# A change to a kernel

A Trainium2 kernel in raw Bass. Each change is traced through the code before it is run; then its result is given, and at the end why.

## The inputs

From the reference program:

~~~python
kernel_name = 'mk_adaln_d2_jaxref_r8_f47d68'
~~~

The reference program's inputs, by name, type and shape:

~~~text
L0_attn_x: float32 [8, 512, 128]
L0_attn_w_in: float32 [256, 128]
L0_attn_b_in: float32 [256]
L0_attn_w_out: float32 [128, 128]
L0_attn_b_out: float32 [128]
L0_attn_m_in_w: float32 [512, 128]
L0_attn_conv_w: float32 [256, 1, 4]
L0_attn_conv_b: float32 [256]
L0_attn_xproj_w: float32 [40, 256]
L0_attn_dt_w: float32 [256, 8]
L0_attn_dt_b: float32 [256]
L0_attn_A_log: float32 [256, 16]
L0_attn_Dp: float32 [256]
L0_attn_m_out_w: float32 [128, 256]
L0_ffn_wg: float32 [128, 8]
L0_ffn_W1: float32 [8, 128, 512]
L0_ffn_b1: float32 [8, 512]
L0_ffn_W2: float32 [8, 512, 128]
L0_ffn_b2: float32 [8, 128]
L0_c: float32 [8, 128]
L0_wmod: float32 [128, 768]
L1_attn_W_qkv: float32 [384, 128]
L1_attn_W_o: float32 [128, 128]
L1_ffn_router_weight: float32 [16, 128]
L1_ffn_e_bias: float32 [16]
L1_ffn_gate_w: float32 [16, 64, 128]
L1_ffn_up_w: float32 [16, 64, 128]
L1_ffn_down_w: float32 [16, 128, 64]
L1_ffn_sh_gate_w: float32 [128, 128]
L1_ffn_sh_up_w: float32 [128, 128]
L1_ffn_sh_down_w: float32 [128, 128]
L1_c: float32 [8, 128]
L1_wmod: float32 [128, 768]
~~~

## The kernel

This version passes the check below. Parts that the changes do not touch are left out, as marked.

~~~python
from contextlib import ExitStack
import concourse.bass as bass
from concourse import mybir
F32 = mybir.dt.float32
BF16 = mybir.dt.bfloat16
U32 = mybir.dt.uint32
ALU = mybir.AluOpType
ACT = mybir.ActivationFunctionType
AX = mybir.AxisListType
ds = bass.ds
P = 128
B = 8
T = 512
N = B * T
NT = N // P
# ... lines 16 to 20 left out
UNITS = 2 * B
XW = T + PAD
EPS = 1e-5
PACK1 = dict(ident=P, center=P, mean=P, eps=1, pick=32, c0=B, c1=B, wmod0=6 * P, wmod1=6 * P,
# ... lines 25 to 32 left out
OFF1, WIDTH1 = offsets(PACK1)
# ... lines 34 to 48 left out
RC = E1 * I1 // P
FC = RC + 1
ROUTED_SCALE = 2.5
PACK4 = dict(router=E1, e_bias=E1, ramp16=E1, before=GROUPS * GROUPS, spread=RC * P, gate_w=FC * P, up_w=FC * P, down_w=FC * P)
OFF4, WIDTH4 = offsets(PACK4)
def setup_stage(nc, x, slots, pack1, W, xT, mod, convW, negA, sel, identb):
    w = lambda name: W[:, OFF1[name][0]:OFF1[name][1]]
    with ExitStack() as ctx:
        sb = lambda name, shape, dt=F32: ctx.enter_context(nc.sbuf_tensor(name, shape, dt))
        sem = lambda name: ctx.enter_context(nc.semaphore(name))
        xtok = sb("xtok", [P, NT, P])
        zeros = sb("zeros", [P, SLOT_TILES * P])
        silu_c = sb("silu_c", [P, 2 * B])
        gsign = sb("gsign", [P, 2, 2, B])
        gabs = sb("gabs", [P, 2, 2, B])
        xps = [ctx.enter_context(nc.psum_tensor(f"xps{i}", [P, 4 * P], F32)) for i in range(2)]
        mps = ctx.enter_context(nc.psum_tensor("mps", [P, 2 * 6 * B], F32))
        w_loaded, x_loaded = sem("w_loaded"), sem("x_loaded")
        xps_ready, xT_ready, silu_ready = sem("xps_ready"), sem("xT_ready"), sem("silu_ready")
        mps_ready, mod_step, conv_step, prepared = sem("mps_ready"), sem("mod_step"), sem("conv_step"), sem("prepared")
        zeroed = sem("zeroed")
        with nc.Block() as block:
            @block.sync
            def _(sp):
                sp.dma_start(W[:, :], pack1).then_inc(w_loaded, 16)
                sp.dma_start(xtok[:, :, :], x.rearrange("(n p) d -> p n d", p=P)).then_inc(x_loaded, 16)
            @block.tensor
            def _(pe):
                pe.wait_ge(w_loaded, 16)
                pe.wait_ge(x_loaded, 16)
                for i in range(NT // 4):
                    if i >= 2:
                        pe.wait_ge(xT_ready, i - 1)
                    for k in range(4):
                        last = nc.tensor.transpose(xps[i % 2][:, k * P:(k + 1) * P], xtok[:, 4 * i + k, :], w("ident"))
                    last.then_inc(xps_ready, 1)
                pe.wait_ge(silu_ready, 1)
                for layer in range(2):
                    wm = w(f"wmod{layer}")
                    for j in range(6):
                        col = (layer * 6 + j) * B
                        last = nc.tensor.matmul(mps[:, col:col + B], wm[:, j * P:(j + 1) * P],
                                                silu_c[:, layer * B:(layer + 1) * B], start=True, stop=True)
                last.then_inc(mps_ready, 1)
            @block.scalar
            def _(act):
                act.wait_ge(w_loaded, 16)
                nc.scalar.activation(silu_c[:, :], W[:, OFF1["c0"][0]:OFF1["c1"][1]], ACT.Silu).then_inc(silu_ready, 1)
                nc.scalar.activation(negA[:, :], w("a_log"), ACT.Exp).then_inc(prepared, 1)
                act.wait_ge(prepared, 1)
                nc.scalar.mul(negA[:, :], negA[:, :], -1.0).then_inc(prepared, 1)
                nc.scalar.copy(identb[:, :], w("ident")).then_inc(prepared, 1)
            @block.vector
            def _(dve):
                for i in range(NT // 4):
                    dve.wait_ge(xps_ready, i + 1)
                    nc.vector.tensor_copy(xT[:, i * 4 * P:(i + 1) * 4 * P], xps[i % 2][:, :]).then_inc(xT_ready, 1)
                dve.wait_ge(mps_ready, 1)
                nc.vector.tensor_copy(mod[:, :, :, :], mps[:, :].rearrange("p (l j b) -> p l j b", l=2, j=6)).then_inc(mod_step, 1)
                dve.wait_ge(mod_step, 1)
                scales = mod[:, :, :, :].rearrange("p l (h j) b -> p l h j b", h=2)
                for layer in range(2):
                    nc.vector.tensor_scalar(scales[:, layer, :, 1, :], scales[:, layer, :, 1, :], 1.0, None, ALU.add).then_inc(mod_step, 1)
                    gate = scales[:, layer, :, 2, :]
                    nc.vector.tensor_scalar(gsign[:, layer], gate, 0.0, 2.0, ALU.is_ge, ALU.mult).then_inc(mod_step, 1)
                    nc.vector.scalar_tensor_tensor(gabs[:, layer], gate, -1.0, gate, ALU.mult, ALU.max).then_inc(mod_step, 1)
                    dve.wait_ge(mod_step, 5 * layer + 4)
                    nc.vector.tensor_scalar(gabs[:, layer], gabs[:, layer], 0.25, None, ALU.max).then_inc(mod_step, 1)
                    dve.wait_ge(mod_step, 5 * layer + 5)
                    nc.vector.scalar_tensor_tensor(gate, gsign[:, layer], -1.0, gabs[:, layer], ALU.add, ALU.mult).then_inc(mod_step, 1)
            @block.gpsimd
            def _(pool):
                nc.gpsimd.memset(zeros[:, :], 0.0).then_inc(conv_step, 1)
                pool.wait_ge(conv_step, 1)
                pool.dma_start(slots[0:SLOT_TILES * P, :].rearrange("(p n) d -> p (n d)", p=P), zeros[:, :]).then_inc(zeroed, 16)
                pool.wait_ge(w_loaded, 16)
                for k in range(KC):
                    nc.gpsimd.tensor_tensor(convW[:, k, :], W[:, OFF1["m_in"][0]:OFF1["m_in"][0] + NCH * P],
                                            w("conv_w")[:, k * NCH * P:(k + 1) * NCH * P], ALU.mult).then_inc(conv_step, 1)
                nc.gpsimd.tensor_copy(sel[:, :, :], w("pick")[0:96, :].unsqueeze(2).to_broadcast([96, 32, P])).then_inc(conv_step, 1)
# ... lines 129 to 180 stand in the diff
        ps = [ctx.enter_context(nc.psum_tensor(f"xp_ps{i}", [P, T], F32)) for i in range(4)]
        sem = lambda name: ctx.enter_context(nc.semaphore(name))
        xp_ps_ready, xp_done, pad_done = sem("xp_ps_ready"), sem("xp_done"), sem("pad_done")
        with nc.Block() as block:
            @block.tensor
            def _(pe):
                with pe.Fori(0, B // 2) as i:
                    for k in range(4):
                        pe.wait_ge(xp_done, 4 * i + k + 1)
                        nc.tensor.matmul(ps[k][:, :], w("w_in")[:, (k % 2) * P:(k % 2 + 1) * P],
                                         hT[:, ds((2 * i + k // 2) * T, T)], start=True, stop=True).then_inc(xp_ps_ready, 1)
            @block.scalar
            def _(act):
                act.sem_inc(xp_done, 4)
                with act.Fori(0, B // 2) as i:
                    for k in range(4):
                        act.wait_ge(xp_ps_ready, 4 * i + k + 1)
                        src = ps[k][:, :] if k % 2 == 0 else ps[k][:, ::-1]
                        nc.scalar.activation(XP[:, ds((4 * i + k + 1) * XW + PAD, T)], src, ACT.Identity,
                                             bias=w("b_in")[:, k % 2:k % 2 + 1]).then_inc(xp_done, 1)
            @block.gpsimd
            def _(pool):
                nc.gpsimd.memset(XP[:, :].rearrange("p (u t) -> p u t", t=XW)[:, :, 0:PAD], 0.0).then_inc(pad_done, 1)
def mamba_stage(nc, W, XP, convW, negA, sel):
    w = lambda name: W[:, OFF1[name][0]:OFF1[name][1]]
    with ExitStack() as ctx:
        sb = lambda name, shape, dt=F32: ctx.enter_context(nc.sbuf_tensor(name, shape, dt))
        ps = lambda name: ctx.enter_context(nc.psum_tensor(name, [P, T], F32))
        sem = lambda name: ctx.enter_context(nc.semaphore(name))
        pre = sb("pre", [P, 4 * T])
        UZ = [sb(f"UZ{i}", [P, 4 * T]) for i in range(2)]
        xd = sb("xd", [P, T])
        ST = [sb(f"ST{i}", [96, T], BF16) for i in range(2)]
        r1 = sb("r1", [96, T])
        m1 = sb("m1", [96, T], BF16)
        xdt = sb("xdt", [P, NCH * T])
        ab = sb("ab", [P, NCH * T])
        DT = [sb(f"DT{i}", [P, NCH * T]) for i in range(2)]
        DU = [sb(f"DU{i}", [P, NCH * T]) for i in range(2)]
        CS = [sb(f"CS{i}", [P, T]) for i in range(4)]
        DA = [sb(f"DA{i}", [P, NCH * T]) for i in range(4)]
        DB = [sb(f"DB{i}", [P, NCH * T]) for i in range(2)]
        H = [sb(f"H{i}", [P, T]) for i in range(8)]
        PR = [sb(f"PR{i}", [P, T]) for i in range(8)]
        YZ = sb("YZ", [P, NCH * T])
        psB = [ps("psB0"), ps("psB1")]
        psC = [ps("psC0"), ps("psC1")]
        psY = [ps("psY0"), ps("psY1")]
        banks = [ps("pp0"), ps("pp1")]
        B_ready, C_ready, Y_done, pp_ready = sem("B_ready"), sem("C_ready"), sem("Y_done"), sem("pp_ready")
        pp_copied, silu_done, softplus_step, cs_ready, dA_ready = (
            sem("pp_copied"), sem("silu_done"), sem("softplus_step"), sem("cs_ready"), sem("dA_ready"))
        mult_done, scan_done, dt_ready, du_ready, fin_step, fin_done = (
            sem("mult_done"), sem("scan_done"), sem("dt_ready"), sem("du_ready"), sem("fin_step"), sem("fin_done"))
        prod_ready, rest_ready, split_step = sem("prod_ready"), sem("rest_ready"), sem("split_step")
        chunk = lambda t, c: t[:, c * T:(c + 1) * T]
        ORDER = (1, 2, 0, 3, 4, 5, 6, 7)
        place = lambda u, k: 0 if isinstance(u, int) and u == UNITS - 1 else ORDER.index(k)
        used = lambda u, k: 8 * u + 7 + place(u, k)
        bank = lambda u, k: banks[(k - 1 if u is None else 7 + place(u, k)) % 2]
        STEPS = {3: (1, 2), 5: (0,), 6: (3,), 7: (4,), 10: (5,), 11: (6,), 12: (7,)}
        def pe_step(pe, k, u, v, pv):
            pp = bank(u, k)
            if u is not None or k > 2:
                pe.wait_ge(pp_copied, (used(u, k) if u is not None else k - 1) - 1)
            if k == 0:
                pe.wait_ge(fin_done, u + 1)
                for c in range(NCH):
                    last = nc.tensor.matmul(pp[:, :], w("m_out")[:, c * P:(c + 1) * P], chunk(YZ, c), start=c == 0, stop=c == NCH - 1)
            elif k in (1, 2):
                for tap in range(KC):
                    last = nc.tensor.matmul(pp[:, :], convW[:, tap, (k - 1) * P:k * P], XP[:, ds((v + 1) * XW + tap, T)],
                                            start=tap == 0, stop=tap == KC - 1)
            elif k in (3, 4):
                last = nc.tensor.matmul(pp[:, :], w("m_in")[:, (k - 1) * P:k * P], XP[:, ds((v + 1) * XW + PAD, T)], start=True, stop=True)
            elif k == 5:
                pe.wait_ge(silu_done, v + 1)
                for c in range(NCH):
                    last = nc.tensor.matmul(pp[0:104, :], w("xproj")[:, c * 104:(c + 1) * 104], chunk(UZ[pv], c), start=c == 0, stop=c == NCH - 1)
            else:
# ... lines 261 to 271 left out
        def pe_turn(pe, u, p, more):
            for j in range(3, NS + 3):
# ... lines 274 to 282 left out
                for c in range(NCH):
# ... lines 284 to 287 left out
                    nc.tensor.matmul(psY[c][:, :], w("ident"), PR[n % 8][:, :],
                                     start=j == 3, stop=j == NS + 2).then_inc(Y_done, 1)
        def act_step(act, k, u, v, pv):
            pp = bank(u, k)
            act.wait_ge(pp_ready, used(u, k) + 1 if u is not None else k)
            if k == 0:
                nc.scalar.copy(XP[:, ds(u * XW + PAD, T)], pp[:, ::-1] if pv else pp[:, :]).then_inc(pp_copied, 1)
            elif k <= 4:
                if u is not None:
                    act.wait_ge(silu_done, v)
                if k <= 2:
                    nc.scalar.activation(chunk(pre, k - 1), pp[:, :], ACT.Identity, bias=w("conv_b")[:, k - 1:k]).then_inc(pp_copied, 1)
                else:
                    nc.scalar.activation(chunk(pre, k - 1), pp[:, :], ACT.Identity).then_inc(pp_copied, 1)
# ... lines 302 to 306 left out
            else:
                if u is not None:
                    act.wait_ge(dt_ready, v)
                nc.scalar.activation(chunk(xdt, k - 6), pp[:, :], ACT.Identity, bias=w("dt_b")[:, k - 6:k - 5]).then_inc(pp_copied, 1)
# ... lines 311 to 315 left out
            if k == 7:
# ... lines 317 to 319 left out
                nc.scalar.activation(ab[:, :], ab[:, :], ACT.Exp, scale=-1.0).then_inc(softplus_step, 1)
                act.wait_ge(softplus_step, 3 * v + 2)
                nc.scalar.activation(ab[:, :], ab[:, :], ACT.Ln, bias=1.0).then_inc(softplus_step, 1)
# ... lines 323 to 340 left out
        def act_da(act, g, s, p, first):
            for c in range(NCH):
                if not first:
                    act.wait_ge(scan_done, 2 * g + c - 7)
                nc.scalar.activation(chunk(DA[s % 4], c), chunk(DT[p], c), ACT.Exp, scale=negA[:, c * NS + s:c * NS + s + 1]).then_inc(dA_ready, 1)
        def dve_state(dve, g, s, p, first):
# ... lines 347 to 349 left out
            nc.vector.tensor_tensor(DB[s % 2][:, :].rearrange("p (c t) -> p c t", c=NCH),
                                    DU[p][:, :].rearrange("p (c t) -> p c t", c=NCH),
                                    psB[s % 2][:, :].unsqueeze(1).to_broadcast([P, NCH, T]), ALU.mult).then_inc(mult_done, 1)
            for c in range(NCH):
# ... lines 354 to 357 left out
                nc.vector.tensor_tensor_scan(H[(2 * s + c) % 8][:, :], chunk(DA[s % 4], c), chunk(DB[s % 2], c), 0.0,
                                             ALU.mult, ALU.add).then_inc(scan_done, 1)
        def dve_dt(dve, v, pv):
# ... lines 361 to 363 left out
            nc.vector.tensor_tensor(DU[pv][:, :], DT[pv][:, :], UZ[pv][:, 0:NCH * T], ALU.mult).then_inc(du_ready, 1)
        def dve_turn(dve, u, p, more):
# ... lines 366 to 378 left out
            for c in range(NCH):
                nc.vector.scalar_tensor_tensor(chunk(YZ, c), chunk(UZ[p], c), w("d_skip")[:, c:c + 1], psY[c][:, :],
                                               ALU.mult, ALU.add).then_inc(fin_step, 1)
            dve.wait_ge(fin_step, 2 * u + 4)
            nc.vector.tensor_tensor(YZ[:, :], YZ[:, :], UZ[p][:, NCH * T:], ALU.mult).then_inc(fin_done, 1)
        def pool_state(pool, g, s):
            for c in range(NCH):
# ... lines 386 to 390 left out
                nc.gpsimd.tensor_tensor(PR[(2 * s + c) % 8][:, :], H[(2 * s + c) % 8][:, :], CS[s % 4][:, :], ALU.mult).then_inc(prod_ready, 1)
        def pool_split_rest(pool, v, pv, copied):
            pool.wait_ge(pp_copied, copied)
# ... lines 394 to 408 left out
        with nc.Block() as block:
            @block.tensor
            def _(pe):
                pe.sem_inc(Y_done, 8)
# ... lines 413 to 417 left out
                with pe.Fori(0, B - 1) as i:
# ... lines 419 to 428 left out
            def _(act):
# ... lines 430 to 436 left out
                with act.Fori(0, B - 1) as i:
# ... lines 438 to 444 left out
            def _(dve):
                dve.sem_inc(fin_step, 2)
# ... lines 447 to 452 left out
                with dve.Fori(0, B - 1) as i:
# ... lines 454 to 458 left out
            def _(pool):
                pool.sem_inc(prod_ready, 8)
# ... lines 461 to 463 left out
                with pool.Fori(0, B - 1) as i:
# ... lines 465 to 468 left out
def mamba_outputs_stage(nc, W, XP, xT, gate):
    w = lambda name: W[:, OFF1[name][0]:OFF1[name][1]]
    with ExitStack() as ctx:
        ps = [ctx.enter_context(nc.psum_tensor(f"wo_ps{i}", [P, T], F32)) for i in range(2)]
        gated = [ctx.enter_context(nc.sbuf_tensor(f"wo_gated{i}", [P, T], F32)) for i in range(2)]
        sem = lambda name: ctx.enter_context(nc.semaphore(name))
        wo_ready, gated_ready, res_done = sem("wo_ready"), sem("gated_ready"), sem("res_done")
        with nc.Block() as block:
            @block.tensor
            def _(pe):
                with pe.Fori(0, B // 2) as i:
                    for u in range(2):
                        b = 2 * i + u
                        pe.wait_ge(gated_ready, b + 1)
                        nc.tensor.matmul(ps[u][:, :], w("w_out"), XP[:, ds((2 * b + 1) * XW + PAD, T)], start=True, stop=False)
                        nc.tensor.matmul(ps[u][:, :], w("w_out"), XP[:, ds((2 * b + 2) * XW + PAD, T)], start=False, stop=True).then_inc(wo_ready, 1)
            @block.vector
            def _(dve):
                dve.sem_inc(gated_ready, 2)
                with dve.Fori(0, B // 2) as i:
                    for u in range(2):
# ... lines 490 to 492 left out
                        nc.vector.tensor_scalar(gated[u][:, :], ps[u][:, :], w("b_out"), gate(b), ALU.add, ALU.mult).then_inc(gated_ready, 1)
            @block.gpsimd
            def _(pool):
                pool.sem_inc(res_done, 2)
                with pool.Fori(0, B // 2) as i:
                    for u in range(2):
                        b = 2 * i + u
                        pool.wait_ge(gated_ready, b + 3)
                        nc.gpsimd.tensor_tensor(xT[:, ds(b * T, T)], xT[:, ds(b * T, T)], gated[u][:, :], ALU.add).then_inc(res_done, 1)
def route_stage(nc, W, W2, pack2, hT, slots, cw, gather_at):
    w = lambda name: W2[:, OFF2[name][0]:OFF2[name][1]]
    with ExitStack() as ctx:
        sb = lambda name, shape, dt=F32: ctx.enter_context(nc.sbuf_tensor(name, shape, dt))
        sem = lambda name: ctx.enter_context(nc.semaphore(name))
# ... lines 507 to 513 left out
        psL = ctx.enter_context(nc.psum_tensor("psL", [P, NT, E0], F32))
        psP = ctx.enter_context(nc.psum_tensor("psP", [P, NT, E0], F32))
        psN = ctx.enter_context(nc.psum_tensor("psN", [P, NT, E0], F32))
        tps = [ctx.enter_context(nc.psum_tensor(f"tps{i}", [P, 4, P], F32)) for i in range(2)]
# ... lines 518 to 520 left out
        wide = lambda t: t[:, :].unsqueeze(2).to_broadcast([P, NT, E0])
        with nc.Block() as block:
# ... lines 523 to 526 left out
            def _(pe):
                pe.wait_ge(loaded, 16)
                for t in range(NT):
                    last = nc.tensor.matmul(psL[:, t, :], hT[:, t * P:(t + 1) * P], w("wg"), start=True, stop=True)
                last.then_inc(logits_ready, 1)
                for i in range(NT // 4):
                    if i >= 2:
                        pe.wait_ge(htok_ready, i - 1)
                    for k in range(4):
                        t = 4 * i + k
                        last = nc.tensor.transpose(tps[i % 2][:, k, :], hT[:, t * P:(t + 1) * P], W[:, 0:P])
# ... lines 538 to 550 left out
            def _(dve):
# ... lines 552 to 562 left out
                then(v.reciprocal(sm[:, :], sm[:, :]))
                then(v.tensor_tensor(sc[:, :, :], ex[:, :, :], wide(sm), ALU.mult))
                then(v.tensor_reduce(top[:, :], sc[:, :, :], AX.X, ALU.max))
                then(v.tensor_tensor(key[:, :, :], sc[:, :, :], wide(top), ALU.is_ge))
                then(v.tensor_tensor(key[:, :, :], key[:, :, :], w("ramp").unsqueeze(1).to_broadcast([P, NT, E0]), ALU.mult))
# ... lines 568 to 571 left out
                then(v.tensor_tensor_scan(incl[:, :, :].rearrange("p e t -> p (e t)"), w("not_first"),
                                          tot[:, :, :].rearrange("p e t -> p (e t)"), 0.0, ALU.mult, ALU.add))
                then(v.tensor_tensor(incl[:, :, :], incl[:, :, :], tot[:, :, :], ALU.subtract))
                then(v.tensor_tensor(pos[:, :, :], psP[:, :, :], incl[:, :, :].rearrange("p e t -> p t e"), ALU.add))
                then(v.tensor_tensor(pos[:, :, :], pos[:, :, :], oh[:, :, :], ALU.mult))
                then(v.tensor_reduce(rank[:, :], pos[:, :, :], AX.X, ALU.add))
                then(v.tensor_scalar(ok[:, :], rank[:, :], float(CAP), None, ALU.is_le))
                then(v.tensor_tensor(cw[:, :], top[:, :], ok[:, :], ALU.mult))
                then(v.tensor_scalar(slot[:, :], m8[:, :], float(-CAP), float(E0 * CAP - 1), ALU.mult, ALU.add))
                then(v.tensor_tensor(slot[:, :], slot[:, :], rank[:, :], ALU.add))
                then(v.tensor_tensor(send[:, :], slot[:, :], w("overflow"), ALU.subtract))
                then(v.tensor_tensor(send[:, :], send[:, :], ok[:, :], ALU.mult))
# ... lines 584 to 595 left out
def experts_stage(nc, W, W2, slots, results, w1, b1, w2):
# ... lines 597 to 599 left out
    with ExitStack() as ctx:
        sb = lambda name, shape, dt=F32: ctx.enter_context(nc.sbuf_tensor(name, shape, dt))
        sem = lambda name: ctx.enter_context(nc.semaphore(name))
# ... lines 603 to 609 left out
        tps = [ctx.enter_context(nc.psum_tensor(f"stp{i}", [P, 4, P], F32)) for i in range(2)]
        psH = [ctx.enter_context(nc.psum_tensor(f"psH{i}", [P, HALF], F32)) for i in range(4)]
        psO = [ctx.enter_context(nc.psum_tensor(f"psO{i}", [P, P], F32)) for i in range(2)]
# ... lines 613 to 620 left out
        with nc.Block() as block:
            @block.sync
            def _(sp):
                for i in range(4):
                    sp.dma_start(stok[:, cuts[i]:cuts[i + 1], :], src[:, cuts[i]:cuts[i + 1], :]).then_inc(s_loaded[i], 16)
                with sp.Fori(0, E0 // 2) as i:
                    for q in range(2):
                        e = 2 * i + q
                        sp.wait_ge(O_ready, RT * e + RT)
                        sp.dma_start(W1R[q][:, :], w1[ds(e * P, P), :]).then_inc(w_loaded[q], 16)
                        sp.dma_start(B1R[q][:, :], b1[ds(e * P, P), :]).then_inc(w_loaded[q], 16)
                        sp.dma_start(W2R[q][:, :, :], w2[ds(e * F0, F0), :].rearrange("(c p) d -> p c d", p=P)).then_inc(w_loaded[q], 16)
            @block.tensor
            def _(pe):
                pe.sem_inc(O_ready, 2 * RT)
                pe.sem_inc(H_ready, 8)
                for g, tiles in enumerate(groups):
# ... lines 638 to 641 left out
                    for k, t in enumerate(tiles):
                        if t in cuts:
                            pe.wait_ge(s_loaded[cuts.index(t)], 16)
                        last = nc.tensor.transpose(tps[g % 2][:, k, :], stok[:, t, :], W[:, 0:P])
                    last.then_inc(tps_ready, 1)
                pe.wait_ge(sT_ready, len(groups))
                with pe.Fori(0, E0 // 2) as i:
                    for q in range(2):
                        pe.wait_ge(w_loaded[q], 48 * i + 48)
                        for n, (at, wide) in enumerate(parts):
                            for f in range(NF):
                                k = 16 * i + 8 * q + 4 * n + f
                                pe.wait_ge(hs_ready, k + 1)
                                nc.tensor.matmul(psH[f][:, 0:wide], W1R[q][:, f * P:(f + 1) * P],
                                                 sT[:, ds((2 * i + q) * CAP + at, wide)], start=True, stop=True).then_inc(H_ready, 1)
# ... lines 657 to 666 left out
            def _(act):
                act.sem_inc(hs_ready, 4)
                with act.Fori(0, E0 // 2) as i:
                    for q in range(2):
                        act.wait_ge(O_ready, RT * (2 * i + q) + RT)
                        for n, (at, wide) in enumerate(parts):
                            for f in range(NF):
                                act.wait_ge(H_ready, 16 * i + 8 * q + 4 * n + f + 9)
                                nc.scalar.activation(hs[q][:, f, at:at + wide], psH[f][:, 0:wide], ACT.Gelu,
                                                     bias=B1R[q][:, f:f + 1]).then_inc(hs_ready, 1)
            @block.vector
            def _(dve):
# ... lines 679 to 682 left out
                dve.sem_inc(yt_ready, 2)
                with dve.Fori(0, E0 // 2) as i:
                    for q in range(2):
                        for r in range(RT):
                            rows = min(ROWS, CAP - r * ROWS)
                            dve.wait_ge(O_ready, RT * (2 * i + q) + r + 1 + 2 * RT)
                            nc.vector.tensor_tensor(yt[0:rows, ds(((2 * i + q) * RT + r) * P, P)], psO[r % 2][0:rows, :],
                                                    w("b2")[0:rows, ds((2 * i + q) * P, P)], ALU.add).then_inc(yt_ready, 1)
            @block.gpsimd
            def _(pool):
                with pool.Fori(0, E0 // 2) as i:
                    for q in range(2):
                        pool.wait_ge(yt_ready, RT * (2 * i + q + 1) + 2)
                        full = (RT - 1) * ROWS
                        pool.dma_start(results[ds((2 * i + q) * CAP, full), :].rearrange("(r p) d -> p r d", p=ROWS),
                                       yt[0:ROWS, ds((2 * i + q) * RT * P, (RT - 1) * P)].rearrange("p (r d) -> p r d", d=P)).then_inc(stored, 16)
                        pool.dma_start(results[ds((2 * i + q) * CAP + full, CAP - full), :],
                                       yt[0:CAP - full, ds(((2 * i + q) * RT + RT - 1) * P, P)]).then_inc(stored, 16)
                pool.wait_ge(stored, 32 * E0)
def combine_stage(nc, W, results, cw, gather_at, xT, gate):
    with ExitStack() as ctx:
        sb = lambda name, shape, dt=F32: ctx.enter_context(nc.sbuf_tensor(name, shape, dt))
        sem = lambda name: ctx.enter_context(nc.semaphore(name))
        gtok, scaled = sb("gtok", [P, NT, P]), sb("scaled", [P, NT, P])
        ps = [ctx.enter_context(nc.psum_tensor(f"gps{i}", [P, 4 * P], F32)) for i in range(2)]
        gathered = [sem(f"gathered{i}") for i in range(NT // 4)]
        scaled_ready, ps_ready, res_done = sem("scaled_ready"), sem("gps_ready"), sem("g_res_done")
        with nc.Block() as block:
# ... lines 711 to 716 left out
            def _(act):
                for t in range(NT):
                    if t % 4 == 0:
                        act.wait_ge(gathered[t // 4], 64)
                    nc.scalar.activation(scaled[:, t, :], gtok[:, t, :], ACT.Copy, scale=cw[:, t:t + 1]).then_inc(scaled_ready, 1)
            @block.tensor
            def _(pe):
                for i in range(NT // 4):
# ... lines 725 to 727 left out
                    for k in range(4):
                        last = nc.tensor.transpose(ps[i % 2][:, k * P:(k + 1) * P], scaled[:, 4 * i + k, :], W[:, 0:P])
                    last.then_inc(ps_ready, 1)
            @block.vector
            def _(dve):
                for i in range(NT // 4):
                    dve.wait_ge(ps_ready, i + 1)
                    x = xT[:, i * T:(i + 1) * T]
                    nc.vector.scalar_tensor_tensor(x, ps[i % 2][:, :], gate(i), x, ALU.mult, ALU.add).then_inc(res_done, 1)
def attention_stage(nc, W, pack3, scratch, m_scratch, hT, xT, identb, gate):
    w = lambda name: W3[:, OFF3[name][0]:OFF3[name][1]]
    ident = W[:, 0:P]
# ... lines 740 to 744 left out
    with ExitStack() as ctx:
        sb = lambda name, shape, dt=F32: ctx.enter_context(nc.sbuf_tensor("a_" + name, shape, dt))
        ps = lambda name: ctx.enter_context(nc.psum_tensor("a_" + name, [P, T], F32))
        sem = lambda name: ctx.enter_context(nc.semaphore("a_" + name))
# ... lines 749 to 763 left out
        psM = [ps("psM0"), ps("psM1")]
        psS = [ps(f"psS{i}") for i in range(4)]
        psO, mb = ps("psO"), ps("mb")
# ... lines 767 to 794 left out
        def turns(eng, body):
            with eng.Fori(0, 3) as i:
# ... lines 797 to 802 left out
        def pe_use(pe, name, n, t2, p1):
            if n is not None:
                pe.wait_ge(mb_used, n)
            if name[0] in "qk":
                last = nc.tensor.matmul(mb[:, :], w("w" + name), hT[:, ds(t2 * T, T)], start=True, stop=True)
# ... lines 808 to 810 left out
            elif name[0] == "G":
                for j in range(QT):
                    last = nc.tensor.transpose(mb[:, j * P:(j + 1) * P], OT[int(name[1]) % 2][:, j * P:(j + 1) * P], ident)
# ... lines 814 to 817 left out
            elif name == "F":
                for j in range(QT):
                    last = nc.tensor.transpose(mb[:, j * P:(j + 1) * P], OTK[:, j, :], ident)
# ... lines 821 to 899 left out
        def act_exps(act, t, p, k):
            for u in range(5):
# ... lines 902 to 907 left out
                nc.scalar.activation(PT[k % 2][u][:, :], psS[(5 * k + u) % 4][:, :], ACT.Exp, scale=DK ** -0.5).then_inc(E_done, 1)
# ... lines 909 to 915 left out
        def act_turn(act, c):
            for slot in range(1, 9):
# ... lines 918 to 921 left out
                if slot == 2 and c.more_m:
                    act.wait_ge(mb_ready, 9 if isinstance(c.t, int) and c.t == 0 else v_used(c.t))
                    nc.scalar.copy(HB[:, :], hT[:, ds((c.t + 1) * T, T)]).then_inc(hb_ready, 1)
# ... lines 925 to 940 left out
        def dve_maxima(dve, n0, t1, half, a, b):
# ... lines 942 to 947 left out
            if b == NG:
# ... lines 949 to 952 left out
                v.tensor_scalar(NR[:, :, :], MX[:, :, hs], -1.0, None, ALU.mult).then_inc(m_step, 1)
# ... lines 954 to 961 left out
        def dve_use(dve, name, n, t, t2, p1):
            dve.wait_ge(mb_ready, n + 1)
            v = nc.vector
            if name[0] in "qk":
# ... lines 966 to 970 left out
                v.tensor_tensor((TB if swap else TA)[:, :], mb[:, :], w("sin" if swap else "cos"), ALU.mult).then_inc(mb_used, 1)
            elif name == "V":
                v.tensor_copy(VA[p1][:, :, :, 0:DK], mb[:, :].rearrange("p (i h r) -> p i h r", i=QT, r=DK)).then_inc(mb_used, 1)
            elif name[0] == "G":
                g = int(name[1])
                o = mb[:, :].rearrange("p (j c r) -> p j c r", j=QT, c=4)
                v.reciprocal(rec[:, :, :], o[:, :, :, DK]).then_inc(x_done, 1)
                dve.wait_ge(x_done, 5 * t + g + 1)
                v.tensor_tensor(OTK[:, :, 32 * g:32 * g + 32].rearrange("p j (c r) -> p j c r", c=4), o[:, :, :, 0:DK],
                                rec[:, :, :].unsqueeze(3).to_broadcast([P, QT, 4, DK]), ALU.mult).then_inc(mb_used, 1)
# ... lines 981 to 988 left out
            else:
                x = xT[:, ds(t * T, T)]
                v.scalar_tensor_tensor(x, mb[:, :], gate(t), x, ALU.mult, ALU.add).then_inc(mb_used, 1)
        def dve_turn(dve, c):
# ... lines 993 to 1003 left out
            for name in TAIL:
                use(name)
                if name == "G3":
                    dve.sem_inc(x_done, 1)
# ... lines 1008 to 1037 left out
        with nc.Block() as block:
# ... lines 1039 to 1079 left out
            def _(act):
# ... lines 1081 to 1083 left out
                nc.scalar.copy(HB[:, :], hT[:, 0:T]).then_inc(hb_ready, 1)
# ... lines 1085 to 1117 left out
def group_route_stage(nc, W4, pack4, hT, identb, spread, cT):
    w = lambda name: W4[:, OFF4[name][0]:OFF4[name][1]]
    with ExitStack() as ctx:
        sb = lambda name, shape, dt=F32: ctx.enter_context(nc.sbuf_tensor("g_" + name, shape, dt))
        sem = lambda name: ctx.enter_context(nc.semaphore("g_" + name))
# ... lines 1123 to 1129 left out
        psL = ctx.enter_context(nc.psum_tensor("g_psL", [P, NT, E1], F32))
        cps = [ctx.enter_context(nc.psum_tensor(f"g_cps{i}", [48, T], BF16)) for i in range(2)]
        loaded, logits_ready, scores_ready, step, cps_ready, cT_ready, spread_ready = (
            sem(n) for n in ("loaded", "logits_ready", "scores_ready", "step", "cps_ready", "cT_ready", "spread_ready"))
        experts = lambda t: t[:, :].unsqueeze(2).to_broadcast([P, NT, E1])
        STEPS = 51
        with nc.Block() as block:
# ... lines 1137 to 1140 left out
            def _(pe):
                pe.wait_ge(loaded, 16)
                for t in range(NT):
                    last = nc.tensor.matmul(psL[:, t, :], hT[:, t * P:(t + 1) * P], w("router"), start=True, stop=True)
# ... lines 1145 to 1163 left out
            def _(dve):
# ... lines 1165 to 1172 left out
                then(v.tensor_tensor(sc[:, :, :], scores[:, :, :], w("e_bias").unsqueeze(1).to_broadcast([P, NT, E1]), ALU.add))
# ... lines 1174 to 1183 left out
                own = gs[:, :, :].unsqueeze(3).to_broadcast(shape)
                other = gs[:, :, :].unsqueeze(2).to_broadcast(shape)
# ... lines 1186 to 1188 left out
                then(v.tensor_tensor(ge[:, :, :, :], ge[:, :, :, :], lower.unsqueeze(1).to_broadcast(shape), ALU.mult))
# ... lines 1190 to 1192 left out
                then(v.tensor_tensor(masked[:, :, :].rearrange("p t (g e) -> p t g e", g=GROUPS), g4,
                                     grank[:, :, :].unsqueeze(3).to_broadcast([P, NT, GROUPS, E1 // GROUPS]), ALU.mult))
                for k in range(TOP_K):
                    then(v.tensor_reduce(best[:, :], masked[:, :, :], AX.X, ALU.max))
                    then(v.tensor_tensor(key[:, :, :], masked[:, :, :], experts(best), ALU.is_ge))
                    then(v.tensor_tensor(key[:, :, :], key[:, :, :], w("ramp16").unsqueeze(1).to_broadcast([P, NT, E1]), ALU.mult))
                    then(v.tensor_reduce(m[:, :], key[:, :, :], AX.X, ALU.max))
                    if k == 0:
                        then(v.tensor_tensor(chosen[:, :, :], key[:, :, :], experts(m), ALU.is_equal))
                        then(v.scalar_tensor_tensor(masked[:, :, :], chosen[:, :, :], -3e38, masked[:, :, :], ALU.mult, ALU.add))
                    else:
                        then(v.tensor_tensor(oh[:, :, :], key[:, :, :], experts(m), ALU.is_equal))
                        then(v.tensor_tensor(chosen[:, :, :], chosen[:, :, :], oh[:, :, :], ALU.add))
                        if k < TOP_K - 1:
                            then(v.scalar_tensor_tensor(masked[:, :, :], oh[:, :, :], -3e38, masked[:, :, :], ALU.mult, ALU.add))
                then(v.tensor_tensor(chosen[:, :, :], chosen[:, :, :], scores[:, :, :], ALU.mult))
                then(v.tensor_reduce(m[:, :], chosen[:, :, :], AX.X, ALU.add))
                then(v.tensor_scalar(m[:, :], m[:, :], 1e-20, None, ALU.add))
                then(v.reciprocal(m[:, :], m[:, :]))
                then(v.tensor_tensor(chosen[:, :, :], chosen[:, :, :], experts(m), ALU.mult))
                then(v.tensor_scalar(chosen[:, :, :], chosen[:, :, :], ROUTED_SCALE, None, ALU.mult))
# ... lines 1214 to 1217 left out
def group_experts_stage(nc, W4, hT, spread, cT, xT, gate):
    w = lambda name: W4[:, OFF4[name][0]:OFF4[name][1]]
    with ExitStack() as ctx:
        sb = lambda name, n: [ctx.enter_context(nc.sbuf_tensor(f"f_{name}{i}", [P, T], F32)) for i in range(n)]
        ps = lambda name, n: [ctx.enter_context(nc.psum_tensor(f"f_{name}{i}", [P, T], F32)) for i in range(n)]
        sem = lambda name: ctx.enter_context(nc.semaphore("f_" + name))
        SG, HU, HC = sb("SG", 2), sb("HU", 2), sb("HC", 3)
        psG, psU, psC, psY = ps("psG", 2), ps("psU", 2), ps("psC", 2), ps("psY", 2)
# ... lines 1226 to 1228 left out
        with nc.Block() as block:
            @block.tensor
            def _(pe):
                pe.sem_inc(D_done, 3)
                with pe.Fori(0, B // 2) as i:
                    for q in range(2):
                        b = 2 * i + q
                        h = hT[:, ds(b * T, T)]
                        for c in range(FC + LAG):
# ... lines 1238 to 1245 left out
                            if c < RC:
                                nc.tensor.matmul(psC[c % 2][:, :], spread[:, c * P:(c + 1) * P], cT[:, ds(b * T, T)], start=True, stop=True).then_inc(C_ready, 1)
# ... lines 1248 to 1255 left out
            def _(act):
                act.sem_inc(SG_ready, 2)
                with act.Fori(0, B // 2) as i:
# ... lines 1259 to 1265 left out
            def _(dve):
                dve.sem_inc(HU_ready, 2)
                dve.sem_inc(HC_ready, 2)
                dve.sem_inc(x_done, 2)
                with dve.Fori(0, B // 2) as i:
                    for q in range(2):
                        b = 2 * i + q
                        for c in range(FC):
# ... lines 1274 to 1277 left out
                            nc.vector.tensor_tensor(HU[r][:, :], SG[r][:, :], psU[r][:, :], ALU.mult).then_inc(HU_ready, 1)
                            dve.wait_ge(HU_ready, n + 3)
                            dve.wait_ge(D_done, n + 1)
                            if c < RC:
                                dve.wait_ge(C_ready, RC * b + c + 1)
                                nc.vector.tensor_tensor(HC[(FC * q + c) % 3][:, :], HU[r][:, :], psC[c % 2][:, :], ALU.mult).then_inc(HC_ready, 1)
# ... lines 1284 to 1286 left out
                        x = xT[:, ds(b * T, T)]
                        nc.vector.scalar_tensor_tensor(x, psY[q][:, :], gate(b), x, ALU.mult, ALU.add).then_inc(x_done, 1)
def output_stage(nc, W, xT, out):
    w = lambda name: W[:, OFF1[name][0]:OFF1[name][1]]
    with ExitStack() as ctx:
        ps = [ctx.enter_context(nc.psum_tensor(f"out_ps{i}", [P, 4 * P], F32)) for i in range(2)]
        tok = ctx.enter_context(nc.sbuf_tensor("out_tok", [P, NT, P], F32))
        sem = lambda name: ctx.enter_context(nc.semaphore(name))
        out_ps_ready, tok_ready, stored = sem("out_ps_ready"), sem("tok_ready"), sem("stored")
        o = out.rearrange("(n p) d -> p n d", p=P)
        with nc.Block() as block:
            @block.tensor
            def _(pe):
                for i in range(NT // 4):
                    if i >= 2:
                        pe.wait_ge(tok_ready, i - 1)
                    for k in range(4):
                        t = 4 * i + k
                        last = nc.tensor.transpose(ps[i % 2][:, k * P:(k + 1) * P], xT[:, t * P:(t + 1) * P], w("ident"))
                    last.then_inc(out_ps_ready, 1)
            @block.vector
            def _(dve):
                for i in range(NT // 4):
                    dve.wait_ge(out_ps_ready, i + 1)
                    nc.vector.tensor_copy(tok[:, 4 * i:4 * i + 4, :], ps[i % 2][:, :].rearrange("p (k d) -> p k d", k=4)).then_inc(tok_ready, 1)
# ... lines 1312 to 1317 left out
def program(nc, ins, out):
    with ExitStack() as ctx:
        sb = lambda name, shape, dt=F32: ctx.enter_context(nc.sbuf_tensor(name, shape, dt))
        W = sb("W", [P, WIDTH1])
        xT = sb("xT", [P, N])
        mod = sb("mod", [P, 2, 6, B])
        modv = lambda layer, j: (lambda b: mod[:, layer, j, :][:, ds(b, 1)])
        identb = sb("identb", [P, P], BF16)
        with ExitStack() as mamba:
            msb = lambda name, shape, dt=F32: mamba.enter_context(nc.sbuf_tensor(name, shape, dt))
# ... lines 1328 to 1331 left out
            setup_stage(nc, ins["x"], ins["slots"], ins["pack1"], W, xT, mod, convW, negA, sel, identb)
            with nc.sbuf_tensor("hT0", [P, N], F32) as hT:
                layernorm_stage(nc, "ln0", W, xT, hT, modv(0, 1), modv(0, 0))
                mamba_inputs_stage(nc, W, hT, XP)
            mamba_stage(nc, W, XP, convW, negA, sel)
            mamba_outputs_stage(nc, W, XP, xT, modv(0, 2))
        slots, results = ins["slots"], ins["results"]
        with ExitStack() as moe:
            msb = lambda name, shape, dt=F32: moe.enter_context(nc.sbuf_tensor(name, shape, dt))
            W2, cw, gather_at = msb("W2", [P, WIDTH2]), msb("cw", [P, NT]), msb("gather_at", [P, NT], U32)
            with nc.sbuf_tensor("hT1", [P, N], F32) as hT:
                layernorm_stage(nc, "ln1", W, xT, hT, modv(0, 4), modv(0, 3))
                route_stage(nc, W, W2, ins["pack2"], hT, slots, cw, gather_at)
            experts_stage(nc, W, W2, slots, results, ins["w1"], ins["b1"], ins["w2"])
            combine_stage(nc, W, results, cw, gather_at, xT, modv(0, 5))
        with nc.sbuf_tensor("hT2", [P, N], F32) as hT:
            layernorm_stage(nc, "ln2", W, xT, hT, modv(1, 1), modv(1, 0))
            attention_stage(nc, W, ins["pack3"], ins["scratch"], ins["m_scratch"], hT, xT, identb, modv(1, 2))
        with ExitStack() as ffn:
            fsb = lambda name, shape, dt=F32: ffn.enter_context(nc.sbuf_tensor(name, shape, dt))
            W4, hT = fsb("W4", [P, WIDTH4]), fsb("hT3", [P, N])
            spread, cT = fsb("spread", [48, RC * P], BF16), fsb("cT", [48, N], BF16)
            layernorm_stage(nc, "ln3", W, xT, hT, modv(1, 4), modv(1, 3))
            group_route_stage(nc, W4, ins["pack4"], hT, identb, spread, cT)
            group_experts_stage(nc, W4, hT, spread, cT, xT, modv(1, 5))
        output_stage(nc, W, xT, out)
def kernel(**inputs):
# ... lines 1359 to 1366 left out
    part["ident"], part["center"] = eye, eye - f(1 / P)
    part["mean"], part["eps"] = np.full((P, P), 1 / P, f), np.full((P, 1), EPS, f)
# ... lines 1369 to 1428 left out
    return r.results[0]["out"].reshape(B, T, P)
~~~

## The check

Each version is built for the chip and then run in the instruction-level simulator with its race detector on. The run must end, and the outputs must be finite and agree with the reference within bounds. A version can fail by a data race, a semaphore race, a deadlock, NaN or inf, wrong values, a read of memory that it has not written, or a refusal by the build. The simulator fills memory that was never written with NaN and refuses most reads of bytes that still belong to an earlier tile.

## Change 1, to the kernel above

~~~diff
--- before.py
+++ after.py
@@ -129,52 +129,67 @@
                 pool.wait_ge(zeroed, 16)
 def layernorm_stage(nc, tag, W, xT, hT, scale, shift):
     center = W[:, OFF1["center"][0]:OFF1["center"][1]]
-    mean = W[:, OFF1["mean"][0]:OFF1["mean"][1]]
+    mean = W[:, OFF1["mean"][0]:OFF1["mean"][0] + 1]
     eps = W[:, OFF1["eps"][0]:OFF1["eps"][1]]
+    ident = W[:, OFF1["ident"][0]:OFF1["ident"][1]]
     with ExitStack() as ctx:
-        sb = lambda name: [ctx.enter_context(nc.sbuf_tensor(f"{tag}_{name}{i}", [P, T], F32)) for i in range(2)]
-        ps = lambda name: [ctx.enter_context(nc.psum_tensor(f"{tag}_{name}{i}", [P, T], F32)) for i in range(2)]
         sem = lambda name: ctx.enter_context(nc.semaphore(f"{tag}_{name}"))
-        sq, sd, rs, xn = sb("sq"), sb("sd"), sb("rs"), sb("xn")
-        xc, var = ps("xc"), ps("var")
-        xc_ready, sq_ready, var_ready, sd_ready = sem("xc_ready"), sem("sq_ready"), sem("var_ready"), sem("sd_ready")
-        rs_ready, xn_ready, h_ready = sem("rs_ready"), sem("xn_ready"), sem("h_ready")
+        sq = [ctx.enter_context(nc.sbuf_tensor(f"{tag}_sq{i}", [P, T], F32)) for i in range(2)]
+        sd, rs = (ctx.enter_context(nc.sbuf_tensor(f"{tag}_{name}", [P, NT], F32)) for name in ("sd", "rs"))
+        xc = [ctx.enter_context(nc.psum_tensor(f"{tag}_xc{i}", [P, T], F32)) for i in range(4)]
+        rb = [ctx.enter_context(nc.psum_tensor(f"{tag}_rb{i}", [P, T], F32)) for i in range(2)]
+        var = ctx.enter_context(nc.psum_tensor(f"{tag}_var", [P, NT], F32))
+        xc_ready, sq_ready, copied, var_ready, sd_ready = (
+            sem("xc_ready"), sem("sq_ready"), sem("copied"), sem("var_ready"), sem("sd_ready"))
+        rs_ready, rb_ready, scaled, h_ready = sem("rs_ready"), sem("rb_ready"), sem("scaled"), sem("h_ready")
+        tile = lambda t, b: t[:, b * T:(b + 1) * T]
         with nc.Block() as block:
             @block.tensor
             def _(pe):
-                with pe.Fori(0, B // 2) as i:
-                    for u in range(2):
-                        pe.wait_ge(xn_ready, 2 * i + u + 1)
-                        nc.tensor.matmul(xc[u][:, :], center, xT[:, ds((2 * i + u) * T, T)], start=True, stop=True).then_inc(xc_ready, 1)
-                    for u in range(2):
-                        pe.wait_ge(sq_ready, 2 * i + u + 1)
-                        nc.tensor.matmul(var[u][:, :], mean, sq[u][:, :], start=True, stop=True).then_inc(var_ready, 1)
+                for b in range(B + 2):
+                    if b < B:
+                        if b >= 4:
+                            pe.wait_ge(copied, b - 3)
+                            pe.wait_ge(sq_ready, b - 3)
+                        nc.tensor.matmul(xc[b % 4][:, :], center, tile(xT, b), start=True, stop=True).then_inc(xc_ready, 1)
+                    if b >= 2:
+                        pe.wait_ge(sq_ready, b - 1)
+                        for k in range(4):
+                            t = 4 * (b - 2) + k
+                            last = nc.tensor.matmul(var[:, t:t + 1], sq[b % 2][:, k * P:(k + 1) * P], mean, start=True, stop=True)
+                        last.then_inc(var_ready, 1)
+                pe.wait_ge(rs_ready, 1)
+                for b in range(B):
+                    if b >= 2:
+                        pe.wait_ge(scaled, b - 1)
+                    for k in range(4):
+                        t = 4 * b + k
+                        last = nc.tensor.matmul(rb[b % 2][:, k * P:(k + 1) * P], rs[:, t:t + 1].to_broadcast([P, P]), ident,
+                                                start=True, stop=True)
+                    last.then_inc(rb_ready, 1)
             @block.scalar
             def _(act):
-                act.sem_inc(h_ready, 2)
-                with act.Fori(0, B // 2) as i:
-                    for u in range(2):
-                        act.wait_ge(xc_ready, 2 * i + u + 1)
-                        nc.scalar.activation(sq[u][:, :], xc[u][:, :], ACT.Square).then_inc(sq_ready, 1)
-                    for u in range(2):
-                        act.wait_ge(var_ready, 2 * i + u + 1)
-                        act.wait_ge(xn_ready, 2 * i + u + 1)
-                        nc.scalar.activation(sd[u][:, :], var[u][:, :], ACT.Sqrt, bias=eps).then_inc(sd_ready, 1)
-                    for u in range(2):
-                        act.wait_ge(xn_ready, 2 * i + u + 3)
-                        nc.scalar.activation(hT[:, ds((2 * i + u) * T, T)], xn[u][:, :], ACT.Identity,
-                                             bias=shift(2 * i + u), scale=scale(2 * i + u)).then_inc(h_ready, 1)
+                for b in range(B):
+                    act.wait_ge(xc_ready, b + 1)
+                    if b >= 2:
+                        act.wait_ge(var_ready, b - 1)
+                    nc.scalar.activation(sq[b % 2][:, :], xc[b % 4][:, :], ACT.Square).then_inc(sq_ready, 1)
+                act.wait_ge(var_ready, B)
+                nc.scalar.activation(sd[:, :], var[:, :], ACT.Sqrt, bias=eps).then_inc(sd_ready, 1)
+                for b in range(B):
+                    act.wait_ge(scaled, b + 1)
+                    nc.scalar.activation(tile(hT, b), tile(hT, b), ACT.Identity, bias=shift(b)).then_inc(h_ready, 1)
             @block.vector
             def _(dve):
-                dve.sem_inc(xn_ready, 2)
-                with dve.Fori(0, B // 2) as i:
-                    for u in range(2):
-                        dve.wait_ge(sd_ready, 2 * i + u + 1)
-                        dve.wait_ge(xn_ready, 2 * i + u + 1)
-                        nc.vector.reciprocal(rs[u][:, :], sd[u][:, :]).then_inc(rs_ready, 1)
-                        dve.wait_ge(rs_ready, 2 * i + u + 1)
-                        dve.wait_ge(h_ready, 2 * i + u + 1)
-                        nc.vector.tensor_tensor(xn[u][:, :], xc[u][:, :], rs[u][:, :], ALU.mult).then_inc(xn_ready, 1)
+                for b in range(B):
+                    dve.wait_ge(xc_ready, b + 1)
+                    nc.vector.tensor_copy(tile(hT, b), xc[b % 4][:, :]).then_inc(copied, 1)
+                dve.wait_ge(sd_ready, 1)
+                nc.vector.reciprocal(rs[:, :], sd[:, :]).then_inc(rs_ready, 1)
+                dve.wait_ge(copied, B)
+                for b in range(B):
+                    dve.wait_ge(rb_ready, b + 1)
+                    nc.vector.scalar_tensor_tensor(tile(hT, b), tile(hT, b), scale(b), rb[b % 2][:, :], ALU.mult, ALU.mult).then_inc(scaled, 1)
 def mamba_inputs_stage(nc, W, hT, XP):
     w = lambda name: W[:, OFF1[name][0]:OFF1[name][1]]
     with ExitStack() as ctx:
~~~

### Trace

1. The diff has one hunk, `layernorm_stage`, which is called four times (ln0 to ln3).
 - `mean` shrinks from [P, P] to one column, and `ident` is a new view of W.
 - SBUF: sq x2 [P, T] stays, sd and rs become [P, NT], and xn goes.
 - PSUM: xc grows from 2 to 4 tiles, rb x2 is new, and var becomes one [P, NT] tile.
 - Semaphores: `copied`, `rb_ready` and `scaled` are new, and `xn_ready` goes.
 - PE: Python loops with xc, var and rb matmuls.
 - ACT: Square, one Sqrt over all tokens, and an in-place Identity on hT.
 - DVE: `tensor_copy` of xc into hT, one reciprocal, and an in-place `scalar_tensor_tensor`.

2. Space. SBUF per partition was 8 x 2048 = 16384 bytes. It is now 2 x 2048 + 2 x 128 = 4352, so it falls. PSUM takes xc 4 banks, rb 2, and var 32 x 4 = 128 bytes in a seventh. Each [P, 512] fp32 tile fills one bank and var does not share with any of them. Seven of eight fit.

3. Do the mathematics hold? `matmul(var[:, t:t+1], sq[...][:, k*P:(k+1)*P], mean)` has a stationary [128, 128] and a moving [128, 1]. Output row m is the sum over features of sq[k, m]/128, since the host fills `mean` with 1/P. That is the variance of token m of tile t. Then `rs[:, t:t+1].to_broadcast([P, P])` as stationary against ident gives out[m, n] = rs[n] on every partition m, so rb column k*P+n is the inverse deviation of the right token. The result is xc * scale * rb + shift, the old formula. The values agree.

4. Operand rules. The [P, 1] source repeats with step 0 within the partition, leaving dim 0 one row per partition. Matmul outputs are 1, 128 or 512 fp32 columns inside one bank. The `scalar_tensor_tensor` takes hT from SBUF, rb from PSUM and a [P, 1] scalar from mod: one PSUM tensor input. `scale(b)` with a Python integer goes through `ds(b, 1)`, as `gate(i)` does in `combine_stage`. Nothing printed is illegal.

5. Accumulation bits. All var matmuls use start=True into one bank, so each clears the bits of that bank, but no data. No column accumulates across matmuls, so earlier columns stay. The same holds for the four writes into each rb bank.

6. Can PE, ACT and DVE block one another?
 - PE b=0,1 issue xc 0 and 1 without waiting. At b=2 PE issues xc2 and waits sq_ready 1, which ACT b=0 gives after xc_ready 1; then var tile group 0 gives var_ready 1.
 - ACT b=2 waits xc_ready 3 and var_ready 1: both have been issued.
 - PE b=4 waits copied 1 and sq_ready 1: DVE b=0 and ACT b=0 give them.
 - PE b=7 waits copied 4, sq_ready 4, then sq_ready 6. ACT b=5 needs var_ready 4, issued by PE at b=5.
 - PE b=9 waits sq_ready 8; ACT b=7 needs var_ready 6, issued at PE b=7.
 - Tail: var_ready 8, Sqrt, sd_ready 1, reciprocal, rs_ready 1, rb 0 and 1, then b=2 waits scaled 1, and b=7 waits scaled 6.
 No cycle appears.

7. Slot reuse. sq[b%2] is rewritten by ACT at b=2 after `act.wait_ge(var_ready, b - 1)` = 1, whose increment sits on the last of four matmuls of group 0; PE completes matmuls in program order. xc[0] is rewritten by PE at b=4 only after both `copied` 1 and `sq_ready` 1, so both readers are finished. rb[0] is rewritten at b=2 after scaled 1. These write-after-read pairs close.

8. In-place use of hT. DVE writes tile b, then reads it after `dve.wait_ge(copied, B)`, which covers the same-engine hazard that the Trainium skill's VectorE page warns of. ACT reads tile b after scaled b+1 and writes it in place. No later DVE instruction in this block touches that tile. rs is written once and read by PE under rs_ready 1; sd is read under sd_ready 1. Each counter has one incrementing engine and only rising thresholds, so no wait is met by a foreign increment.

9. What orders the two readers of an xc bank? ACT has `act.wait_ge(xc_ready, b + 1)` and then, for b=0 and 1, at once `nc.scalar.activation(sq[b % 2][:, :], xc[b % 4][:, :], ACT.Square)`. DVE has `dve.wait_ge(xc_ready, b + 1)` and then `nc.vector.tensor_copy(tile(hT, b), xc[b % 4][:, :])`. For b=0 both wait for xc_ready 1 and both read all 512 columns of xc[0], on all 128 partitions. DVE waits on nothing that ACT increments, and ACT waits on nothing that DVE increments before this point.

10. Is that closed elsewhere? `copied` and `sq_ready` are awaited together only by PE, which protects the next write and says nothing about the two reads. In the removed code DVE reached xc[u] only after `dve.wait_ge(sd_ready, ...)`; sd followed var, which followed sq, so the Square had ended before DVE read that bank. That chain goes with the hunk. At b=2 ACT also waits var_ready 1, which may shift the two apart, yet orders nothing between them. At b=7 the pair is the same on xc[3].

11. Does a pair of reads matter? The Trainium skill's page on PSUM says that two different engines on one bank and one 32-partition quadrant at the same time collide, ScalarE read with VectorE read included, and that the readers can get wrong data. Both engines here are released by the same increment at b=0, so the overlap is expected at once rather than merely possible. The check counts a bank conflict as a data race. Whether its detector also applies the rule to two reads is not shown, which leaves some room for a pass.

12. Weighing. Space, arithmetic, accumulation, slot reuse, semaphore counts and progress close by steps 2 to 8. The remaining fault is the unordered ACT and DVE read of each xc bank, first on xc[0] in ln0, right after xc_ready reaches 1. It would be met before any value is compared. The forecast is a PSUM bank conflict; if the detector ignores two reads, the version should pass.

Verdict before the run: it fails with a data race (chance of passing: 45 in 100).

### Result

The version failed with a data race.

~~~text
PsumBankConflict: PSUM bank conflict (core 0): Activation READ(ln0_xc0) and the earlier DVE READ(ln0_xc0) both use PSUM bank 0, partitions 0-31, and nothing orders them: the earlier instruction is DVE instruction #20 and engine Activation is only synchronized with DVE instructions through #19.
Prior Instruction I-323 : DVE TensorCopy wait:S[ln0_xc_ready]>=1 out=[dt.float32@hT0_set:[[4096, 128], [1, 512]]] in=[dt.float32@ln0_xc0_set:[[512, 128], [1, 512]]]  update:S[ln0_copied]++1
Current Instruction I-281 : ACT Activation wait:S[ln0_xc_ready]>=1 out=[dt.float32@ln0_sq0_set:[[512, 128], [1, 512]]] in=[dt.float32@ln0_xc0_set:[[512, 128], [1, 512]], 0, 1, 0] func=ActivationFunctionType.Square  update:S[ln0_sq_ready]++1
~~~

## Trying a fix

Steps 9 and 10 found it: ACT's Square (I-281) and the DVE copy (I-323) both wait only for ln0_xc_ready >= 1 before reading ln0_xc0 in bank 0. A repair can order each pair; the existing sq_ready count b + 1 on DVE does so before every copy, without a new semaphore.

~~~diff
--- before.py
+++ after.py
@@ -184,4 +184,5 @@
                 for b in range(B):
                     dve.wait_ge(xc_ready, b + 1)
+                    dve.wait_ge(sq_ready, b + 1)
                     nc.vector.tensor_copy(tile(hT, b), xc[b % 4][:, :]).then_inc(copied, 1)
                 dve.wait_ge(sd_ready, 1)
~~~

The Square of tile b completes before the copy of tile b starts, in all four calls. PE still waits for both readers before it reuses the bank. No cycle arises: sq_ready 1 needs only xc_ready 1, and at PE b=7 copied 4 needs sq_ready 4, whose var_ready 2 comes from PE b=3. Only ACT raises sq_ready, in order. The remaining risk is a hidden fault in the step-0 stationary operand or in numerical agreement. Chance of passing: 88 in 100.

The patched version passed the check.

The run confirms that one wait per tile, `dve.wait_ge(sq_ready, b + 1)`, cures the fault in the simulator; the patched version was not run on a chip. It gives up the overlap of a tile's Square with its copy and keeps the rest of the change. `pe.wait_ge(sq_ready, b - 3)` is redundant: PE has already waited `sq_ready` b - 2 one trip earlier, and `copied` b - 3 now implies it too. The printed lines show no other place to mend.

## Why change 1 failed

The rule that decides is that two engines may not use one PSUM bank and quadrant unordered, reads included. It stands both in the message and in the Trainium skill's PSUM page, which measured a ScalarE read with a VectorE read raising the error on 20 of 20 executes, mostly with wrong data. Overlap is likely here on a chip; not run. Before the change, DVE's wait on `sd_ready` protected these reads.

The trace in hindsight. The decision came in steps 9 to 11, which hold. The recount gives 16384 and 4352 bytes, seven PSUM banks, and the same semaphore values at b = 2, 5, 7 and 9. One remark in step 8 is false: not all thresholds only rise, since PE waits `sq_ready` 2 at b = 3 and then `pe.wait_ge(sq_ready, b - 3)` = 1 at b = 4. It is harmless, because a lower threshold is already met. The result settles the doubt of step 11: the detector does apply the bank rule to two reads, so the room left for a pass was not there. The patched version keeps the xc, var, rb and sq schedules that steps 3, 5, 6 and 7 closed, which supports them in the simulator.

To carry over. When a change lets two engines use one PSUM bank in the same quadrant, check that a wait or a chain of waits orders the two uses with each other, even where both only read. A shared wait on the producer is not enough, because it orders neither reader after the other.
